# A change to a kernel

A Trainium2 kernel in Tile for eight cores. Each change is traced through the code before it is run; then its result is given, and at the end why.

## The inputs

From the reference program:

~~~python
kernel_name = 'mk_hybrid_d1_jaxref_r8_4b864a'
~~~

The reference program's inputs, by name, type and shape, before any split over the cores:

~~~text
L0_attn_a_hidden_states: bfloat16 [32, 256, 128]
L0_attn_a_Wq: bfloat16 [128, 128]
L0_attn_a_bq: bfloat16 [128]
L0_attn_a_Wk: bfloat16 [128, 128]
L0_attn_a_bk: bfloat16 [128]
L0_attn_a_Wv: bfloat16 [128, 128]
L0_attn_a_bv: bfloat16 [128]
L0_attn_a_rel_bias: bfloat16 [32, 16]
L0_attn_b_qkv_proj: bfloat16 [384, 128]
L0_attn_b_qkv_bias: bfloat16 [384]
L0_attn_b_out_proj: bfloat16 [128, 128]
L0_attn_b_out_bias: bfloat16 [128]
L0_ffn_sg: bfloat16 [352, 128]
L0_ffn_su: bfloat16 [352, 128]
L0_ffn_sd: bfloat16 [128, 352]
L0_ffn_rg: bfloat16 [7, 352, 128]
L0_ffn_ru: bfloat16 [7, 352, 128]
L0_ffn_rd: bfloat16 [7, 128, 352]
L0_ffn_wr: bfloat16 [7, 128]
L0_ffn_rb: bfloat16 [7]
~~~

## The kernel

This version passes the check below. Parts that the changes do not touch are left out, as marked.

~~~python
import numpy as np
import ml_dtypes
import concourse.bass as bass
import concourse.tile as tile
from concourse import mybir
from contextlib import ExitStack
BF = mybir.dt.bfloat16
F16 = mybir.dt.float16
F32 = mybir.dt.float32
ACT = mybir.ActivationFunctionType
ALU = mybir.AluOpType
AX = mybir.AxisListType
PSUM = bass.MemoryType.PSUM
# ... lines 14 to 17 left out
def _bucket_onehot():
    n = np.arange(384) - 127
    nn = np.maximum(n, 0)
    ns = np.maximum(nn, 1).astype(np.float32)
    large = 16 + (np.log(ns / 16).astype(np.float32) / np.float32(np.log(2.0)) * 16).astype(np.int32)
    large = np.minimum(large, 31)
    bucket = np.where(nn < 16, nn, large)
    oh = np.zeros((32, 384), np.float32)
    oh[bucket, np.arange(384)] = 1.0
    oh[0, :] -= 1.0
    return oh
def _const_table():
# ... lines 30 to 33 left out
    def add(name, arr):
        nonlocal pos
        full = np.zeros((128, arr.shape[1]), np.float32)
        full[:arr.shape[0]] = arr
        cols[name] = (pos, pos + arr.shape[1])
        pos += arr.shape[1]
        parts.append(full)
# ... lines 41 to 47 stand in the diff
        for k in range(2):
            sel[32 * r + k, k, :] = 1.0
    add("hones", (p[:, None] // 8 == np.arange(16)[None, :]))
    add("sel", sel.reshape(128, 256))
    return np.concatenate(parts, 1), cols
def kernel(tc, ins, outs):
    nc = tc.nc
    out = outs[0]
    I = {k.replace("L0_", ""): v for k, v in ins.items()}
    with ExitStack() as es:
        cp = es.enter_context(tc.tile_pool(name="const", bufs=1))
        wp = es.enter_context(tc.tile_pool(name="work", bufs=2))
        sp = es.enter_context(tc.tile_pool(name="small", bufs=4))
        tiles = {}
        def T(name, shape, dt):
            if name not in tiles:
                tiles[name] = cp.tile(shape, dt, name=name)
            return tiles[name]
        xin = I["attn_a_hidden_states"]
        x_bf = T("x_bf", [128, 2, 2, 2, 128], BF)
        cst, col = _const_table()
        cdram = nc.inline_tensor(cst.astype(np.float16), name="ctab")
        idram = nc.inline_tensor(np.eye(128).astype(ml_dtypes.bfloat16), name="itab")
        ctab = T("ctab_sb", [128, cst.shape[1]], F16)
        identb = T("identb", [128, 128], BF)
        relb = T("relb", [32, 16], BF)
        wqkv = T("wqkv", [128, 3, 128], BF)
        bqk = T("bqk", [128, 2], BF)
        bv_bc = T("bv_bc", [128, 128], BF)
        rb_bc = T("rb_bc", [128, 7], BF)
        bo_bc = T("bo_bc", [128, 128], BF)
        wr_n = T("wr_n", [7, 128], BF)
        def load_x(eng, b):
            eng.dma_start(out=x_bf[:, b // 2, :, b % 2, :], in_=xin[b].rearrange("(t p) h -> p t h", p=128))
        load_x(nc.sync, 0)
        load_x(nc.scalar, 1)
        nc.sync.dma_start(out=relb[:], in_=I["attn_a_rel_bias"][:, :])
        nc.scalar.dma_start(out=ctab[:], in_=cdram[:, :])
        load_x(nc.sync, 2)
        load_x(nc.scalar, 3)
        nc.sync.dma_start(out=wqkv[:, 1, :], in_=I["attn_a_Wk"][:, :])
        nc.scalar.dma_start(out=wqkv[:, 0, :], in_=I["attn_a_Wq"][:, :])
        nc.sync.dma_start(out=bqk[:, 1:2], in_=I["attn_a_bk"].rearrange("(p o) -> p o", o=1))
        nc.sync.dma_start(out=bqk[:, 0:1], in_=I["attn_a_bq"].rearrange("(p o) -> p o", o=1))
        nc.sync.dma_start(out=wqkv[:, 2, :], in_=I["attn_a_Wv"][:, :])
        nc.gpsimd.dma_start(out=bv_bc[:], in_=I["attn_a_bv"].rearrange("(o h) -> o h", o=1).broadcast_to([128, 128]))
        nc.gpsimd.dma_start(out=identb[:], in_=idram[:, :])
        nc.gpsimd.dma_start(out=rb_bc[:], in_=I["ffn_rb"].rearrange("(o h) -> o h", o=1).broadcast_to([128, 7]))
        nc.gpsimd.dma_start(out=bo_bc[:], in_=I["attn_b_out_bias"].rearrange("(o h) -> o h", o=1).broadcast_to([128, 128]))
        def C(name, rows=128):
# ... lines 98 to 103 stand in the diff
        maskJ = T("maskJ", [128, 4], F32)
        nc.vector.tensor_copy(out=maskJ[:], in_=C("maskJ"))
        rb_f = T("rb_f", [128, 7], F32)
# ... lines 107 to 114 stand in the diff
        woT = T("woT", [128, 128], BF)
        dnat = T("dnat", [128, 22, 128], BF)
        dT = T("dT", [128, 22, 128], BF)
        def load_weights(after):
            L = []
            tr = lambda o, i: L.append(nc.sync.dma_start_transpose(out=o, in_=i))
            ld = lambda o, i: L.append(nc.sync.dma_start(out=o, in_=i))
            R = I["ffn_rd"]
            S = I["ffn_sd"]
            ld(wr_n[:], I["ffn_wr"][:, :])
            tr(gT[:, 0:1, :], I["ffn_sg"][:, :])
            tr(gT[:, 1:8, :].rearrange("h e i -> h (e i)").unsqueeze(1), I["ffn_rg"].rearrange("e i h -> (e i) h"))
            tr(uT[:, 0:1, :], I["ffn_su"][:, :])
            tr(uT[:, 1:8, :].rearrange("h e i -> h (e i)").unsqueeze(1), I["ffn_ru"].rearrange("e i h -> (e i) h"))
            ld(dnat[:, 0:2, :].rearrange("p a b -> p (a b)"), S[:, 0:256])
            ld(dnat[:, 2:16, :].rearrange("p (e c) i -> p e (c i)", c=2), R[:, :, 0:256].rearrange("e h i -> h e i"))
            ld(dnat[:, 16:20, 64:128], R[0:7:2, :, 256:320].rearrange("e h i -> h e i"))
            ld(dnat[:, 17:20, 0:64], R[1:7:2, :, 256:320].rearrange("e h i -> h e i"))
            ld(dnat[:, 16, 0:64], S[:, 256:320])
            for k in range(1, 4):
                ld(dnat[:, 20:22, 32 * k:32 * k + 32], R[k - 1:7:4, :, 320:352].rearrange("e h i -> h e i"))
            ld(dnat[:, 20, 0:32], S[:, 320:352])
            ld(dnat[:, 21, 0:32], R[3, :, 320:352])
            tr(wbT[:].unsqueeze(1), I["attn_b_qkv_proj"][:, :])
# ... lines 139 to 145 stand in the diff
        bbn = T("bbn", [128, 3], BF)
        won = T("won", [128, 128], BF)
        wrT = T("wrT", [128, 7], BF)
        Vt = T("Vt", [128, 2, 2, 2, 16, 9], F16)
        nc.gpsimd.memset(Vt[:, :, :, :, :, 8:9], 1.0)
        drams = []
        wtp = [[T(f"wtp{a}{b}", [128, 4, 128], F16) for b in range(2)] for a in range(2)]
        Vbd = [T(f"Vbd{a}", [128, 16, 4, 32], F16) for a in range(2)]
        bnd = T("bnd", [128, 4, 2, 16], BF)
        def bound(ps, tag, q, k, c):
            pn = ps.tile([128, 2, 4, 16], F32, name="pn", tag=tag)
            for i, src in enumerate((q, k)):
                sq = wp.tile([128, 512], BF, name="sq", tag="sq")
                nc.gpsimd.tensor_tensor(out=sq[:], in0=src, in1=src, op=ALU.mult)
                for t in range(4):
# ... lines 161 to 168 stand in the diff
                    nc.vector.bn_stats(out=st[:, i, :], in_=src(g + i))
                for i in range(2):
                    nc.vector.bn_aggr(out=mv[:, i, :], in_=st[:, i, :])
# ... lines 172 to 192 stand in the diff
            mx = sp.tile([128, 4, 8], F32, name="mx", tag="mx")
            for t in range(4):
                nc.vector.max(out=mx[:, t, :], in_=lg[:, t, :])
            df = sp.tile([128, 4], F32, name="df", tag="df")
            nc.vector.tensor_tensor(out=df[:], in0=mx[:, :, 0], in1=mx[:, :, 1], op=ALU.subtract)
            th = sp.tile([128, 4], F32, name="th", tag="th")
            nc.scalar.activation(out=th[:], in_=df[:], func=ACT.Tanh, scale=0.5)
            k1 = sp.tile([128, 4, 8], F32, name="k1", tag="k1")
# ... lines 201 to 217 stand in the diff
                drams.append(wd)
                nc.sync.dma_start(out=wd[:, :], in_=wT[:])
                wb = wp.tile([128, 7, 512], F16, name="wball", tag="wball", bufs=1)
                wda = wd[:, :]
                for (e0, e1) in ((0, 3), (3, 7)):
# ... lines 223 to 249 stand in the diff
                nc.tensor.matmul(dst[:], lhsT=w[:, ci // 2, ci % 2 * 128:ci % 2 * 128 + 128], rhs=xs(ci // 2))
                return
            n, e0, i0 = (2, 2 * (ci - 16), 256) if ci < 20 else (4, 4 * (ci - 20), 320)
# ... lines 253 to 268 stand in the diff
                up(u, uT, ci, xu)
                sg = wp.tile([128, 512], F16, name="sg", tag="sg", bufs=6)
                nc.scalar.activation(out=sg[:], in_=g[:], func=ACT.Silu)
                hh = wp.tile([128, 512], F16, name="hh", tag="hh", bufs=4)
                nc.vector.tensor_tensor(out=hh[:], in0=sg[:], in1=u[:], op=ALU.mult)
# ... lines 274 to 287 stand in the diff
        xnT = T("xnT", [128, 2, 512], F16)
        QT = T("QT", [128, 2, 2, 2, 128], F16)
        Km = T("Km", [128, 4, 2, 2, 2, 128], F16)
        x2s = [T(f"x2s{h}", [128, 4, 128], F32) for h in range(2)]
        x2r = [T(f"x2r{h}", [128, 4, 128], F32) for h in range(2)]
        x3 = T("x3", [128, 8, 128], F32)
        y = T("y", [128, 2, 4, 128], BF)
        bot = T("bot", [128, 128], F32)
        bbf = T("bbf", [128, 3], F32)
        gath = nc.dram_tensor("gath", [32, 256, 128], BF)
        f2 = lambda a: a.rearrange("p a b -> p (a b)")
        jobs = [(wrT[:], [wr_n[:]])]
        for c0 in range(0, 22, 8):
# ... lines 301 to 319 stand in the diff
                nc.vector.tensor_copy(out=xnT[:, bp, :], in_=pt[:])
                pk = ps0.tile([128, 512], F32, name="pk", tag="b")
                nc.tensor.matmul(pk[:], lhsT=wqkv[:, 1, :], rhs=xnT[:, bp, :])
                kb = wp.tile([128, 512], F16, name="kb", tag="kb")
                nc.scalar.activation(out=kb[:], in_=pk[:], func=ACT.Identity, bias=bqkf[:, 1:2])
                pq = ps0.tile([128, 512], F32, name="pq", tag="b")
# ... lines 326 to 328 left out
                for j in range(4):
                    nc.vector.tensor_scalar_mul(out=Km[:, j, bp].rearrange("p a b f -> p (a b f)"), in0=kb[:], scalar1=maskJ[:, j:j + 1])
                pv = ps0.tile([128, 512], F32, name="pvv", tag="b")
                for t in range(4):
# ... lines 333 to 357 stand in the diff
                    h = 4 * r + j
                    if bp not in pvt:
                        pvt[bp] = [psM.tile([128, 2, 16, 9], F32, name="pvo", tag="acc"), 0]
                    o, cnt = pvt[bp]
# ... lines 362 to 368 stand in the diff
                        rc = sp.tile([128, 2, 16], F32, name="rc", tag="rc")
                        nc.vector.reciprocal(out=rc[:], in_=o[:, :, :, 8])
                        at = wp.tile([128, 2, 16, 8], F32, name="at", tag="at")
                        nc.vector.tensor_tensor(out=at[:], in0=o[:, :, :, 0:8],
# ... lines 373 to 384 stand in the diff
                            rs = slice(32 * r, 32 * r + 32)
# ... lines 386 to 398 stand in the diff
                    for i, (bp, r, j) in enumerate(grp):
                        rs = slice(32 * r, 32 * r + 32)
                        for bb in range(2):
                            sq = psS.tile([128, 2, 128], F32, name="sq_", tag="sc")
# ... lines 403 to 413 stand in the diff
                            pq_ = wp.tile([128, 2, 128], BF, name="pq_", tag="pq_")
                            nc.scalar.activation(out=pq_[:], in_=sq[:], func=ACT.Exp, bias=nm[:])
                            pp = psM.tile([128, 2, 128], BF, name="pp", tag="m")
                            for kc in range(2):
# ... lines 418 to 476 stand in the diff
                    e2 = wp.tile([128, 16, 32], BF, name="e2", tag="e2")
                    nc.scalar.activation(out=e2[:], in_=e1[:], func=ACT.Exp)
                    e3 = wp.tile([128, 16, 32], BF, name="e3", tag="e3")
# ... lines 480 to 506 stand in the diff
                for q in range(4):
                    inc = cc.remote_dma_broadcast_einops(gv[hf, q], y[:, hf, q, :], remote_sem=cc.sems[q], repeat="R (t p) f -> S t R p f",
                                                         sizes={"t": 8, "p": 16})
                    rows = lambda a: a.rearrange("(t b) (h n) f -> b h t n f", b=4, h=2)[q, hf]
                    cc.wait_inc(cc.sems[q], inc, acquire=[rows(gath[:, :, :])])
# ... lines 512 to 547 stand in the diff
~~~

## The check

Each version is built for the chip and then run in the instruction-level simulator with its race detector on. The run must end, and the outputs must be finite and agree with the reference within bounds. A version can fail by a data race, a semaphore race, a deadlock, NaN or inf, wrong values, a read of memory that it has not written, or a refusal by the build. The simulator fills memory that was never written with NaN and refuses most reads of bytes that still belong to an earlier tile. Tile gives a tile its slot at its first write; tiles of one tag take their slots in the order in which the code first writes them, while other ready work may be reordered; a deadlock over slots is found when the kernel is built.

## Change 1, to the kernel above

~~~diff
--- before.py
+++ after.py
@@ -41,7 +41,10 @@
     add("ident", np.eye(128))
     add("maskJ", np.stack([(p % 32) // 8 == j for j in range(4)], 1).astype(np.float32))
     add("flip", np.eye(128)[::-1])
-    add("onehot", _bucket_onehot())
+    oh = _bucket_onehot()
+    add("onehot", oh)
+    add("oh31", np.repeat(oh[:, 382:383], 128, 1))
+    add("ohc", oh[:, 128:192] - oh[:, 382:383])
     add("onesB", (p[:, None] // 32 == (np.arange(32)[None, :] // 8)).astype(np.float32))
     sel = np.zeros((128, 2, 128), np.float32)
     for r in range(4):
@@ -98,6 +101,7 @@
             a, b = col[name]
             return ctab[0:rows, a:b]
         ident, flip, onehot, onesB, hones = C("ident"), C("flip"), C("onehot", 32), C("onesB"), C("hones")
+        oh31, ohc = C("oh31", 32), C("ohc", 32)
         sel = C("sel").rearrange("p (k c) -> p k c", k=2)
         bqkf = T("bqkf", [128, 2], F32)
         nc.vector.tensor_copy(out=bqkf[:], in_=bqk[:])
@@ -107,8 +111,10 @@
         nc.gpsimd.tensor_copy(out=rb_f[:], in_=rb_bc[:])
         negh = T("negh", [128, 8], F32)
         nc.gpsimd.memset(negh[:], -0.5)
-        toep = T("toep", [128, 4, 4, 256], F16)
-        fdram = nc.dram_tensor("fdram", [16, 384], F16)
+        toep = T("toep", [128, 4, 4, 128], F16)
+        toc = T("toc", [32, 4, 4, 32], F16)
+        ec = T("ec", [128, 16], F32)
+        Vx = T("Vx", [128, 2, 2, 16, 9], F16)
         gT = T("gT", [128, 8, 352], BF)
         uT = T("uT", [128, 8, 352], BF)
         wbT = T("wbT", [128, 384], BF)
@@ -139,7 +145,8 @@
             tr(woT[:].unsqueeze(1), I["attn_b_out_proj"][:, :])
             ld(bbn[:], I["attn_b_qkv_bias"].rearrange("(i c) -> i c", c=3))
             for x in L:
-                order(x, after)
+                if after is not None:
+                    order(x, after)
         def order(later, earlier):
             tc.add_manual_dep(later.ins, earlier.ins.name, mybir.DependencyInfo(mybir.DependencyClass.NoSync, mybir.DependencyReason.DATA),
                               reason="queue order")
@@ -161,8 +168,9 @@
                     nc.tensor.matmul(pn[:, i, t, :], lhsT=sq[:, t * 128:(t + 1) * 128], rhs=hones, start=(i == 0 and t == 0), stop=True,
                                      skip_group_check=True)
             nc.vector.tensor_reduce(out=bnd[:, c], in_=pn[:].rearrange("p a t h -> p a h t"), axis=AX.X, op=ALU.max)
-        def layernorm(src, n, dst, eng=None):
-            for g in range(0, n, 2):
+        def ln_steps(src, tiles, dst, eng=None):
+            done = []
+            for g in tiles[::2]:
                 st = sp.tile([128, 2, 6], F32, name="ln_st", tag="ln_st")
                 mv = sp.tile([128, 2, 2], F32, name="ln_mv", tag="ln_mv")
                 for i in range(2):
@@ -172,21 +180,35 @@
                 rs = sp.tile([128, 2], F32, name="ln_rs", tag="ln_rs")
                 ve = sp.tile([128, 2], F32, name="ln_ve", tag="ln_ve")
                 nc.vector.tensor_scalar_add(out=ve[:], in0=mv[:, :, 1], scalar1=1e-5)
-                nc.gpsimd.tensor_tensor(out=rs[:], in0=ve[:], in1=negh[:, 0:2], op=ALU.pow)
+                pw = nc.gpsimd.tensor_tensor(out=rs[:], in0=ve[:], in1=negh[:, 0:2], op=ALU.pow)
+                done.append((g, mv, rs))
+                yield pw
+            for (g, mv, rs) in done:
                 for i in range(2):
                     (eng or nc.vector).tensor_scalar(out=dst[:, g + i, :], in0=src(g + i), scalar1=mv[:, i, 0:1], scalar2=rs[:, i:i + 1],
-                                            op0=ALU.subtract, op1=ALU.mult)
-        def ffn_prep(which, hf, xsrc, pm, tg, nd, by_dma=False):
+                                                     op0=ALU.subtract, op1=ALU.mult)
+                yield None
+        def ffn_prep(which, hf, xsrc, ready, pm, nd, by_dma=False):
             xnt = wp.tile([128, 4, 128], F16, name="xnt", tag="xnt")
-            layernorm(lambda i: xsrc[:, hf * 4 + i, :], 4, xnt, nc.gpsimd if by_dma else None)
-            pt = pm.tile([128, 4, 128], F16, name="ptf", tag=tg)
+            src = lambda i: xsrc[:, hf * 4 + i, :]
+            for pr in range(2):
+                while not ready(pr):
+                    yield
+                for _ in ln_steps(src, [2 * pr, 2 * pr + 1], xnt, nc.gpsimd if by_dma else None):
+                    yield
+            pt = pm.tile([128, 4, 128], F16, name="ptf", tag="m")
             for t in range(4):
                 nc.tensor.transpose(pt[:, t, :], xnt[:, t, :], ident)
+            yield
             xT = wp.tile([128, 512], F16, name="xT", tag="xT")
             nc.vector.tensor_copy(out=xT[:], in_=pt[:].rearrange("p a b -> p (a b)"))
-            pl = pm.tile([128, 4, 7], F32, name="pl", tag=tg)
+            xw = wp.tile([128, 8, 512], F16, name="xw", tag="xw")
+            st[which, hf] = (xT, xw, [0])
+            yield
+            pl = pm.tile([128, 4, 7], F32, name="pl", tag="m")
             for t in range(4):
                 nc.tensor.matmul(pl[:, t, :], lhsT=xT[:, t * 128:(t + 1) * 128], rhs=wrT[:], start=(t == 0), stop=True, skip_group_check=True)
+            yield
             lg = sp.tile([128, 4, 8], F32, name="lg", tag="lg")
             nc.vector.memset(lg[:, :, 7:8], -1e30)
             nc.vector.tensor_tensor(out=lg[:, :, 0:7], in0=pl[:], in1=rb_f[:].unsqueeze(1).broadcast_to([128, 4, 7]), op=ALU.add)
@@ -201,17 +223,19 @@
             nc.vector.tensor_tensor(out=k1[:], in0=lg[:], in1=mx[:, :, 0:1].broadcast_to([128, 4, 8]), op=ALU.is_ge)
             k2 = sp.tile([128, 4, 8], F32, name="k2", tag="k2")
             nc.vector.tensor_tensor(out=k2[:], in0=lg[:], in1=mx[:, :, 1:2].broadcast_to([128, 4, 8]), op=ALU.is_ge)
+            yield
             w2 = sp.tile([128, 4], F32, name="w2", tag="w2")
             nc.vector.tensor_scalar(out=w2[:], in0=th[:], scalar1=-0.5, scalar2=0.5, op0=ALU.mult, op1=ALU.add)
             nc.vector.tensor_tensor(out=k1[:], in0=k1[:], in1=th[:].unsqueeze(2).broadcast_to([128, 4, 8]), op=ALU.mult)
             nc.vector.tensor_tensor(out=k2[:], in0=k2[:], in1=w2[:].unsqueeze(2).broadcast_to([128, 4, 8]), op=ALU.mult)
-            xw = wp.tile([128, 8, 512], F16, name="xw", tag="xw")
             if by_dma:
                 wc = sp.tile([128, 4, 8], F16, name="wc", tag="wc")
                 nc.vector.tensor_tensor(out=wc[:], in0=k1[:], in1=k2[:], op=ALU.add)
-                pw = pm.tile([8, 4, 128], F16, name="pwT", tag=tg)
+                yield
+                pw = pm.tile([8, 4, 128], F16, name="pwT", tag="m")
                 for t in range(4):
                     nc.tensor.transpose(pw[:, t, :], wc[:, t, :], ident)
+                yield
                 wT = wp.tile([8, 512], F16, name="wT8", tag="wT8")
                 nc.vector.tensor_copy(out=wT[:], in_=pw[:].rearrange("p a b -> p (a b)"))
                 wd = nc.dram_tensor(f"wd{which}{hf}{int(len(drams))}", [8, 512], F16)
@@ -223,27 +247,39 @@
                     nc.sync.dma_start(out=wb[:, e0:e1, :], in_=bass.AP(wda.tensor, wda.offset + 512 * e0, [[0, 128], [1, 512 * (e1 - e0)]]))
                 for i in range(7):
                     nc.gpsimd.tensor_tensor(out=xw[:, i + 1, :], in0=xT[:], in1=wb[:, i, :], op=ALU.mult)
-                return xT, xw
+                st[which, hf][2][0] = 7
+                return
             wt = wtp[which][hf]
             nc.vector.tensor_tensor(out=wt[:].rearrange("p t (r k) -> p t k r", r=4)[:, :, 0:2, :],
                                     in0=k1[:].rearrange("p t (k r) -> p t k r", k=2),
                                     in1=k2[:].rearrange("p t (k r) -> p t k r", k=2), op=ALU.add)
-            pw = pm.tile([128, 4, 128], F16, name="pwT", tag=tg)
+            yield
+            pw = pm.tile([128, 4, 128], F16, name="pwT", tag="m")
             for t in range(4):
                 nc.tensor.transpose(pw[:, t, :], wt[:, t, :], ident)
+            yield
             wT = wp.tile([128, 512], F16, name="wT", tag="wT")
             nc.vector.tensor_copy(out=wT[:], in_=pw[:].rearrange("p a b -> p (a b)"))
+            pbs = {}
+            def bcast(i):
+                r, k = i % 4, i // 4
+                pbs[i] = pm.tile([128, 512], F32, name="pb", tag="m")
+                nc.tensor.matmul(pbs[i][:], lhsT=sel[32 * r:32 * r + 32, k, :], rhs=wT[32 * r:32 * r + 32, :], tile_position=(32 * r, 0))
+            yield
+            bcast(0)
+            bcast(1)
+            yield
             for i in range(7):
-                r, k = i % 4, i // 4
-                pb = pm.tile([128, 512], F32, name="pb", tag=tg)
-                nc.tensor.matmul(pb[:], lhsT=sel[32 * r:32 * r + 32, k, :], rhs=wT[32 * r:32 * r + 32, :], tile_position=(32 * r, 0))
+                if i < 5:
+                    bcast(i + 2)
                 if i < nd:
-                    nc.vector.tensor_tensor(out=xw[:, i + 1, :], in0=xT[:], in1=pb[:], op=ALU.mult)
+                    nc.vector.tensor_tensor(out=xw[:, i + 1, :], in0=xT[:], in1=pbs[i][:], op=ALU.mult)
                 else:
                     wb = wp.tile([128, 512], F16, name="wb", tag="wb")
-                    nc.scalar.copy(out=wb[:], in_=pb[:])
+                    nc.scalar.copy(out=wb[:], in_=pbs[i][:])
                     nc.gpsimd.tensor_tensor(out=xw[:, i + 1, :], in0=xT[:], in1=wb[:], op=ALU.mult)
-            return xT, xw
+                st[which, hf][2][0] = i + 1
+                yield
         CHUNKS = [0, 1, 2, 3, 4, 5, 16, 6, 7, 17, 8, 9, 20, 10, 11, 18, 12, 13, 14, 15, 19, 21]
         def up(dst, w, ci, xs):
             if ci < 16:
@@ -253,16 +289,20 @@
             m = 128 // n
             for k in range(n):
                 nc.tensor.matmul(dst[m * k:m * k + m, :], lhsT=w[:, e0 + k, i0:i0 + m], rhs=xs(e0 + k), tile_position=(0, m * k))
-        def ffn_half(hf, xsrc, st, dst, pg, po):
-            xT, xw = st
+        def ffn_half(which, hf, xsrc, dst, pg, po, bg):
+            xT, xw, have = st[which, hf]
             xu = lambda e: xT[:] if e == 0 else xw[:, e, :]
             acc = po.tile([128, 4, 128], F32, name="acc", tag="acc")
             pend = []
+            top = lambda ci: ci // 2 if ci < 16 else 2 * (ci - 16) + 1 if ci < 20 else 4 * (ci - 20) + 3
             def down(ci, hh):
                 for t in range(4):
                     nc.tensor.matmul(acc[:, t, :], lhsT=hh[:, t * 128:(t + 1) * 128], rhs=dT[:, ci, :],
                                      start=(ci == CHUNKS[0] and t == 0), stop=True, skip_group_check=True)
             for ci in CHUNKS:
+                bg()
+                while have[0] < top(ci):
+                    bg()
                 g = pg.tile([128, 512], F32, name="g", tag="g")
                 up(g, gT, ci, lambda e: xT[:])
                 u = pg.tile([128, 512], F32, name="u", tag="u")
@@ -274,14 +314,10 @@
                 pend.append((ci, hh))
                 if len(pend) > 2:
                     down(*pend.pop(0))
-                yield
             while pend:
+                bg()
                 down(*pend.pop(0))
             nc.vector.tensor_tensor(out=dst, in0=acc[:], in1=xsrc[:, hf * 4:hf * 4 + 4, :], op=ALU.add)
-        def run(gen, events):
-            for i, _ in enumerate(gen):
-                for f in events.get(i, ()):
-                    f()
         xn = T("xn", [128, 2, 2, 2, 128], F16)
         xres = T("xres", [128, 2, 4, 128], F32)
         x1 = T("x1", [128, 8, 128], F32)
@@ -301,19 +337,25 @@
             c1 = min(22, c0 + 8)
             jobs.append((dT[:, c0:c1, :].rearrange("p a b -> p (a b)"), [dnat[:, i, :] for i in range(c0, c1)]))
         with tc.tile_pool(name="ps0", bufs=2, space=PSUM) as ps0:
-            pf = ps0.tile([16, 384], F32, name="pf", tag="a")
-            nc.tensor.matmul(pf[:], lhsT=relb[:], rhs=onehot)
-            fsb = T("fsb", [16, 384], F16)
-            nc.scalar.copy(out=fsb[:], in_=pf[:])
-            nc.sync.dma_start(out=fdram[:, :], in_=fsb[:])
-            fa = fdram[:, :]
-            for j in range(4):
-                tl = nc.sync.dma_start(out=toep[:, :, j, :], in_=bass.AP(fa.tensor, fa.offset + 384 * j, [[1, 128], [4 * 384, 4], [1, 256]]))
-            load_weights(tl)
+            for c in range(4):
+                pf = ps0.tile([128, 32, 16], F32, name="pf", tag="t")
+                for q in range(32):
+                    nc.tensor.matmul(pf[:, q, :], lhsT=onehot[:, c * 32 + q:c * 32 + q + 128], rhs=relb[:], start=(q == 0), stop=True,
+                                     skip_group_check=True)
+                nc.scalar.copy(out=toep[:, :, :, c * 32:c * 32 + 32].rearrange("p r j q -> p q (r j)"), in_=pf[:])
+            pf = ps0.tile([32, 32, 16], F32, name="pfc", tag="t")
+            for q in range(32):
+                nc.tensor.matmul(pf[:, q, :], lhsT=ohc[:, q:q + 32], rhs=relb[:], start=(q == 0), stop=True, skip_group_check=True)
+            nc.scalar.copy(out=toc[:].rearrange("p r j q -> p q (r j)"), in_=pf[:])
+            pe = ps0.tile([128, 16], F32, name="pe", tag="t")
+            nc.tensor.matmul(pe[:], lhsT=oh31, rhs=relb[:])
+            nc.scalar.activation(out=ec[:], in_=pe[:], func=ACT.Exp)
             kbs = []
+            last_pow = None
             for bp in range(2):
                 xv = x_bf[:, bp].rearrange("p a b f -> p (a b) f")
-                layernorm(lambda i: xv[:, i, :], 4, xn[:, bp].rearrange("p a b f -> p (a b) f"))
+                for pw in ln_steps(lambda i: xv[:, i, :], [0, 1, 2, 3], xn[:, bp].rearrange("p a b f -> p (a b) f")):
+                    last_pow = pw or last_pow
                 pt = ps0.tile([128, 512], F16, name="pt", tag="a")
                 for t in range(4):
                     nc.tensor.transpose(pt[:, t * 128:(t + 1) * 128], xn[:, bp, t // 2, t % 2, :], ident)
@@ -333,25 +375,30 @@
                     nc.tensor.matmul(pv[:, t * 128:(t + 1) * 128], lhsT=xnT[:, bp, t * 128:(t + 1) * 128], rhs=wqkv[:, 2, :])
                 nc.scalar.copy(out=Vt[:, bp, :, :, :, 0:8].rearrange("p a b h d -> p (a b) h d"), in_=pv[:].rearrange("p (t h d) -> p t h d", t=4, h=16))
                 kbs.append(kb)
-            for b in range(4):
-                for hf in range(2):
-                    nc.gpsimd.tensor_tensor(out=xres[:, hf, b, :], in0=x_bf[:, b // 2, hf, b % 2, :], in1=bv_bc[:], op=ALU.add)
+                nc.vector.tensor_tensor(out=Vx[:, bp], in0=Vt[:, bp, 0], in1=ec[:].unsqueeze(1).unsqueeze(3).broadcast_to([128, 2, 16, 9]),
+                                        op=ALU.mult)
+            load_weights(None)
+            for hf in range(2):
+                for b in range(4):
+                    order(nc.gpsimd.tensor_tensor(out=xres[:, hf, b, :], in0=x_bf[:, b // 2, hf, b % 2, :], in1=bv_bc[:], op=ALU.add), last_pow)
             for a in range(2):
                 for b in range(2):
-                    nc.gpsimd.memset(wtp[a][b][:], 0.0)
-                nc.gpsimd.memset(Vbd[a][:], 0.0)
-        def run_job(pm):
-            dst, srcs = jobs.pop(0)
-            pw = pm.tile([128, 1024], BF, name="pw", tag="m")
-            o = 0
-            for s in srcs:
-                n = s.shape[0]
-                nc.tensor.transpose(pw[:, o:o + n], s, identb[0:n, 0:n])
-                o += n
-            nc.vector.tensor_copy(out=dst, in_=pw[:, 0:o])
-        def attn_a(hf, safe, psS, psM, per_group):
+                    order(nc.gpsimd.memset(wtp[a][b][:], 0.0), last_pow)
+                order(nc.gpsimd.memset(Vbd[a][:], 0.0), last_pow)
+        def weight_jobs(pm):
+            for dst, srcs in jobs:
+                pw = pm.tile([128, 1024], BF, name="pw", tag="m")
+                o = 0
+                for s in srcs:
+                    n = s.shape[0]
+                    nc.tensor.transpose(pw[:, o:o + n], s, identb[0:n, 0:n])
+                    o += n
+                yield
+                nc.vector.tensor_copy(out=dst, in_=pw[:, 0:o])
+                yield
+        def attn_a(hf, safe, psS, psM, bg):
             banks = [(bp, r, j) for bp in range(2) for j in range(4) for r in range(4)]
-            groups = [banks[i:i + 3] for i in range(0, 32, 3)]
+            groups = [banks[i:i + 2] for i in range(0, 32, 2)]
             pvt = {}
             def emit_pv(grp, pt_):
                 for i, (bp, r, j) in enumerate(grp):
@@ -362,7 +409,8 @@
                     for bb in range(2):
                         for kc in range(2):
                             c0 = bb * 256 + (1 - kc) * 128
-                            nc.tensor.matmul(o[:, bb, h, :], lhsT=pt_[:, i, c0:c0 + 128], rhs=Vt[:, bp, kc, bb, h, :],
+                            v = Vx[:, bp, bb, h, :] if hf == 1 and kc == 0 and not safe else Vt[:, bp, kc, bb, h, :]
+                            nc.tensor.matmul(o[:, bb, h, :], lhsT=pt_[:, i, c0:c0 + 128], rhs=v,
                                              start=(cnt == 0 and bb == 0 and kc == 0), stop=True, skip_group_check=True)
                     pvt[bp][1] += 1
                     if pvt[bp][1] == 16:
@@ -373,12 +421,13 @@
                                                 in1=rc[:].unsqueeze(3).broadcast_to([128, 2, 16, 8]), op=ALU.mult)
                         nc.vector.tensor_tensor(out=x1[:, hf * 4 + 2 * bp:hf * 4 + 2 * bp + 2, :], in0=at[:].rearrange("p a h d -> p a (h d)"),
                                                 in1=xres[:, hf, 2 * bp:2 * bp + 2, :], op=ALU.add)
+                        x1_ready.add((hf, bp))
             prev = None
             for grp in groups:
                 n = len(grp)
-                pT = wp.tile([128, 3, 512], BF, name="pT", tag="pT")
+                pT = wp.tile([128, 2, 512], BF, name="pT", tag="pT", bufs=3)
                 if not safe:
-                    sc = psS.tile([128, 3, 512], F32, name="sc", tag="sc")
+                    sc = psS.tile([128, 2, 512], F32, name="sc", tag="sc")
                     for u in range(4):
                         bb, kc = u // 2, 1 - u % 2
                         for i, (bp, r, j) in enumerate(grp):
@@ -386,13 +435,16 @@
                             nc.tensor.matmul(sc[:, i, u * 128:u * 128 + 128], lhsT=Km[rs, j, bp, kc, bb, :], rhs=QT[rs, bp, hf, bb, :],
                                              start=(u == 0), stop=False, tile_position=(32 * r, 0), skip_group_check=True)
                     for i, (bp, r, j) in enumerate(grp):
-                        c0, w = (128, 128) if hf == 0 else (0, 256)
-                        nc.tensor.matmul(sc[:, i, :].rearrange("p (b c) -> p b c", b=2)[:, :, c0:c0 + w], lhsT=flip,
-                                         rhs=toep[:, r, j, 0:w].unsqueeze(1).broadcast_to([128, 2, w]), start=False, stop=True, skip_group_check=True)
+                        sv = sc[:, i, :].rearrange("p (b c) -> p b c", b=2)
+                        if hf == 1:
+                            nc.tensor.matmul(sv[:, :, 128:160], lhsT=flip[0:32, :], rhs=toc[:, r, j, :].unsqueeze(1).broadcast_to([32, 2, 32]),
+                                             start=False, stop=False, tile_position=(0, 0), skip_group_check=True)
+                        c0 = 128 * (1 - hf)
+                        nc.tensor.matmul(sv[:, :, c0:c0 + 128], lhsT=flip, rhs=toep[:, r, j, :].unsqueeze(1).broadcast_to([128, 2, 128]),
+                                         start=False, stop=True, skip_group_check=True)
+                    nc.scalar.activation(out=pT[:, 0:n, :], in_=sc[:, 0:n, :], func=ACT.Exp)
                     if prev is not None:
                         emit_pv(*prev)
-                    per_group(psM)
-                    nc.scalar.activation(out=pT[:, 0:n, :], in_=sc[:, 0:n, :], func=ACT.Exp)
                 else:
                     if prev is not None:
                         emit_pv(*prev)
@@ -403,11 +455,13 @@
                             for kc in range(2):
                                 nc.tensor.matmul(sq[:, kc, :], lhsT=QT[rs, bp, hf, bb, :], rhs=Km[rs, j, bp, kc, bb, :],
                                                  start=(kc == 0), stop=False, tile_position=(32 * r, 0), skip_group_check=True)
-                            if hf == 0:
-                                nc.tensor.matmul(sq[:, 0, :], lhsT=toep[:, r, j, 0:128], rhs=flip, start=False, stop=True, skip_group_check=True)
-                            else:
-                                nc.tensor.matmul(sq[:, 1, :], lhsT=toep[:, r, j, 0:128], rhs=flip, start=False, stop=True, skip_group_check=True)
-                                nc.tensor.matmul(sq[:, 0, :], lhsT=toep[:, r, j, 128:256], rhs=flip, start=False, stop=True, skip_group_check=True)
+                            if hf == 1:
+                                h = 4 * r + j
+                                nc.tensor.matmul(sq[:, 0, :], lhsT=tocp[:, r, j, :], rhs=flip[0:32, :], start=False, stop=False, tile_position=(0, 0),
+                                                 skip_group_check=True)
+                                nc.tensor.matmul(sq[:, 0, :], lhsT=oh31, rhs=relb[:, h:h + 1].broadcast_to([32, 128]), start=False, stop=False,
+                                                 tile_position=(0, 0), skip_group_check=True)
+                            nc.tensor.matmul(sq[:, hf, :], lhsT=toep[:, r, j, :], rhs=flip, start=False, stop=True, skip_group_check=True)
                             nm = sp.tile([128, 1], F32, name="nm", tag="nm")
                             nc.vector.tensor_reduce(out=nm[:], in_=sq[:], axis=AX.XY, op=ALU.max)
                             nc.vector.tensor_scalar_mul(out=nm[:], in0=nm[:], scalar1=-1.0)
@@ -418,59 +472,67 @@
                                 nc.tensor.transpose(pp[:, 1 - kc, :], pq_[:, kc, :], identb[:])
                             nc.vector.tensor_copy(out=pT[:, i, bb * 256:bb * 256 + 256], in_=pp[:].rearrange("p a b -> p (a b)"))
                 prev = (grp, pT)
+                bg()
+            bg()
             emit_pv(*prev)
         def all_to_all(hf):
             with tc.collective(replica_groups=GROUPS, shared_outs=[x2r[hf][:]], sems=1) as cc:
                 (recv,) = cc.sems
                 inc = cc.remote_dma_broadcast_einops(x2r[hf][:], x2s[hf][:], remote_sem=recv, rearrange="R (S p) t f -> S (R p) t f")
                 cc.wait_inc(recv, inc, acquire=[x2r[hf][:]])
-        def attn_b(hf, safe, ps, tg, psM):
+        def attn_b(hf, safe, psM, extra):
+            mt = lambda shape, dt, name: psM.tile(shape, dt, name=name, tag="m")
             xb = wp.tile([128, 4, 128], F16, name="xb", tag="xnt")
-            layernorm(lambda i: x2r[hf][:, i, :], 4, xb)
-            ptb = ps.tile([128, 4, 128], F16, name="ptb", tag=tg)
+            for _ in ln_steps(lambda i: x2r[hf][:, i, :], [0, 1, 2, 3], xb):
+                yield
+            ptb = mt([128, 4, 128], F16, "ptb")
             for t in range(4):
                 nc.tensor.transpose(ptb[:, t, :], xb[:, t, :], ident)
-            xbT = wp.tile([128, 512], F16, name="xbT", tag="xT")
+            yield
+            xbT = wp.tile([128, 512], F16, name="xbT", tag="xbT")
             nc.vector.tensor_copy(out=xbT[:], in_=f2(ptb[:]))
             xbn = xbT[:].rearrange("h (l n) -> h l n", n=16)
+            yield
             QTb = wp.tile([128, 32, 16], F16, name="QTb", tag="QTb")
             Kb = wp.tile([128, 32, 16], F16, name="Kb", tag="Kb")
             Xm = wp.tile([128, 4, 32, 16], F16, name="Xm", tag="Xm")
-            pk = ps.tile([128, 512], F32, name="pkb", tag=tg)
+            pk = mt([128, 512], F32, "pkb")
             nc.tensor.matmul(pk[:], lhsT=wbT[:, 1:384:3], rhs=xbT[:])
+            pq = mt([128, 512], F32, "pqb")
+            nc.tensor.matmul(pq[:], lhsT=wbT[:, 0:384:3], rhs=xbT[:])
+            yield
             nc.scalar.activation(out=f2(Kb[:]), in_=pk[:], func=ACT.Identity, bias=bbf[:, 1:2])
-            pq = ps.tile([128, 512], F32, name="pqb", tag=tg)
-            nc.tensor.matmul(pq[:], lhsT=wbT[:, 0:384:3], rhs=xbT[:])
             nc.vector.tensor_scalar(out=f2(QTb[:]), in0=pq[:], scalar1=bbf[:, 0:1], scalar2=SCALE, op0=ALU.add, op1=ALU.mult)
-            for j in range(4):
-                nc.vector.tensor_scalar_mul(out=Xm[:, j], in0=(QTb if safe else Kb)[:], scalar1=maskJ[:, j:j + 1])
-            XmV = Xm[:].rearrange("p j l n -> p (j l) n")
+            yield
             wv = wbT[:, 2:384:3].rearrange("e (r j d) -> e j r d", r=4, j=4)
-            PT = wp.tile([128, 4, 32, 16], BF, name="PT", tag="PT")
-            pv = ps.tile([128, 16, 4, 8], F32, name="pvb", tag=tg)
+            pv = mt([128, 16, 4, 8], F32, "pvb")
             for i in range(16):
                 for j in range(4):
                     nc.tensor.matmul(pv[32 * j:32 * j + 32, i], lhsT=xbn[:, :, i], rhs=wv[:, j], tile_position=(0, 32 * j),
                                      start=(i == 0), stop=True, skip_group_check=True)
             for j in range(4):
-                js = slice(32 * j, 32 * j + 32)
-                nc.vector.tensor_copy(out=Vbd[hf][js, :, :, 8 * j:8 * j + 8], in_=pv[js])
-            exps = []
-            for r in range(4):
-                rs = slice(32 * r, 32 * r + 32)
-                p_, t_ = (psM, "m") if r == 2 else (ps, tg)
-                s_ = p_.tile([128, 32, 16], F32, name="sb", tag=t_)
+                nc.vector.tensor_scalar_mul(out=Xm[:, j], in0=(QTb if safe else Kb)[:], scalar1=maskJ[:, j:j + 1])
+                if j == 1:
+                    yield
+            XmV = Xm[:].rearrange("p j l n -> p (j l) n")
+            yield
+            PT = wp.tile([128, 4, 32, 16], BF, name="PT", tag="PT")
+            sr = {}
+            def scores(rr):
+                for r in rr:
+                    sr[r] = mt([128, 32, 16], F32, "sb") if r != 3 or extra is None else extra()
                 for n in range(16):
-                    mm = nc.tensor.matmul(s_[:, :, n], lhsT=XmV[rs, :, n], rhs=(Kb if safe else QTb)[rs, :, n],
-                                     tile_position=(32 * r, 0), start=(n == 0), stop=True, skip_group_check=True)
-                if not safe:
-                    exps.append(nc.scalar.activation(out=PT[:, r], in_=s_[:], func=ACT.Exp))
-                    if r == 2:
-                        tc.add_manual_dep(exps[0].ins, mm.ins.name, mybir.DependencyInfo(mybir.DependencyClass.Sync, mybir.DependencyReason.DATA),
-                                          reason="one run of Exp")
-                else:
+                    for r in rr:
+                        rs = slice(32 * r, 32 * r + 32)
+                        nc.tensor.matmul(sr[r][:, :, n], lhsT=XmV[rs, :, n], rhs=(Kb if safe else QTb)[rs, :, n],
+                                         tile_position=(32 * r, 0), start=(n == 0), stop=True, skip_group_check=True)
+            def exps(rr):
+                for r in rr:
+                    if not safe:
+                        nc.scalar.activation(out=PT[:, r], in_=sr[r][:], func=ACT.Exp)
+                        continue
                     mx_ = sp.tile([128, 16], F32, name="mxb", tag="mxb")
-                    sv = s_[:].rearrange("p m n -> p n m")
+                    sv = sr[r][:].rearrange("p m n -> p n m")
                     nc.vector.tensor_reduce(out=mx_[:], in_=sv, axis=AX.X, op=ALU.max)
                     e1 = wp.tile([128, 16, 32], F32, name="e1", tag="e1")
                     nc.vector.tensor_tensor(out=e1[:], in0=sv, in1=mx_[:].unsqueeze(2).broadcast_to([128, 16, 32]), op=ALU.subtract)
@@ -480,27 +542,56 @@
                     for n in range(16):
                         nc.vector.transpose(out=e3[:, n, :], in_=e2[:, n, :])
                     nc.vector.tensor_copy(out=PT[:, r].rearrange("p l n -> p n l"), in_=e3[:])
+            vb = lambda j: nc.vector.tensor_copy(out=Vbd[hf][32 * j:32 * j + 32, :, :, 8 * j:8 * j + 8], in_=pv[32 * j:32 * j + 32])
+            if extra is None:
+                scores([0, 1])
+                vb(0)
+                vb(1)
+                yield
+                exps([0, 1])
+                vb(2)
+                vb(3)
+                yield
+                scores([2, 3])
+                yield
+                exps([2, 3])
+            else:
+                vb(0)
+                vb(1)
+                yield
+                vb(2)
+                vb(3)
+                scores([0, 1, 2, 3])
+                exps([0, 1, 2, 3])
+            yield
             if not safe:
-                bound(ps, tg, f2(QTb[:]), f2(Kb[:]), 2 + hf)
-            po_ = psM.tile([128, 32, 16], F32, name="pob", tag="m")
-            pd = ps.tile([128, 512], F32, name="pdb", tag=tg)
-            for r in range(4):
-                rs = slice(32 * r, 32 * r + 32)
-                nc.tensor.matmul(pd[rs, :], lhsT=onesB, rhs=f2(PT[:, r]), tile_position=(0, 32 * r))
-                for n in range(16):
-                    nc.tensor.matmul(po_[rs, :, n], lhsT=Vbd[hf][:, n, r, :], rhs=PT[:, r, :, n], tile_position=(0, 32 * r),
-                                     start=(n == 0), stop=True, skip_group_check=True)
-            rec = wp.tile([128, 512], F32, name="rec", tag="rec")
-            nc.vector.reciprocal(out=rec[:], in_=pd[:])
-            outT = wp.tile([128, 512], F16, name="outT", tag="outT")
-            nc.vector.tensor_tensor(out=outT[:], in0=f2(po_[:]), in1=rec[:], op=ALU.mult)
+                bound(psM, "m", f2(QTb[:]), f2(Kb[:]), 2 + hf)
             x2b = wp.tile([128, 4, 128], F32, name="x2b", tag="x2b")
             for t in range(4):
                 nc.gpsimd.tensor_tensor(out=x2b[:, t, :], in0=x2r[hf][:, t, :], in1=bot[:], op=ALU.add)
-            px = ps.tile([128, 4, 128], F32, name="px", tag=tg)
+            yield
+            pd = mt([128, 512], F32, "pdb")
+            for r in range(4):
+                nc.tensor.matmul(pd[32 * r:32 * r + 32, :], lhsT=onesB, rhs=f2(PT[:, r]), tile_position=(0, 32 * r))
+            yield
+            rec = wp.tile([128, 512], F32, name="rec", tag="rec")
+            nc.vector.reciprocal(out=rec[:], in_=pd[:])
+            po_ = mt([128, 32, 16], F32, "pob")
+            for n in range(16):
+                for r in range(4):
+                    nc.tensor.matmul(po_[32 * r:32 * r + 32, :, n], lhsT=Vbd[hf][:, n, r, :], rhs=PT[:, r, :, n], tile_position=(0, 32 * r),
+                                     start=(n == 0), stop=True, skip_group_check=True)
+            yield
+            outT = wp.tile([128, 512], F16, name="outT", tag="outT")
+            nc.vector.tensor_tensor(out=outT[:], in0=f2(po_[:]), in1=rec[:], op=ALU.mult)
+            yield
+            px = mt([128, 4, 128], F32, "px")
             for i in range(4):
                 nc.tensor.matmul(px[:, i, :], lhsT=outT[:, i * 128:(i + 1) * 128], rhs=woT[:])
+            yield
             nc.vector.tensor_tensor(out=x3[:, hf * 4:hf * 4 + 4, :], in0=px[:], in1=x2b[:], op=ALU.add)
+            x3_ready.add(hf)
+            yield
         def gather_out(hf):
             gv = gath[:, :, :].rearrange("(t b) (h r p) f -> h b t r p f", b=4, h=2, r=8)
             with tc.collective(replica_groups=GROUPS, shared_outs=[gath[:, hf * 128:hf * 128 + 128, :]], sems=4) as cc:
@@ -512,36 +603,86 @@
             for q in range(4):
                 rows = lambda a: a.rearrange("(t b) (h n) f -> b h t n f", b=4, h=2)[q, hf]
                 nc.sync.dma_start(out=rows(out[:, :, :]), in_=rows(gath[:, :, :]))
+        st = {}
+        x1_ready = set()
+        x3_ready = set()
+        def late_consts(psM):
+            for bp in range(2):
+                bound(psM, "m", QT[:, bp].rearrange("p a b f -> p (a b f)"), kbs[bp][:], bp)
+                yield
+            nc.vector.tensor_copy(out=bbf[:], in_=bbn[:])
+            pbo = psM.tile([128, 128], F32, name="pbo", tag="m")
+            nc.tensor.matmul(pbo[:], lhsT=bbn[:, 2:3].broadcast_to([128, 128]), rhs=woT[:])
+            yield
+            nc.vector.tensor_tensor(out=bot[:], in0=pbo[:], in1=bo_bc[:], op=ALU.add)
+            yield
         def forward(safe):
             k = int(safe)
-            with tc.tile_pool(name=f"psM{k}", bufs=1, space=PSUM) as psM:
-                def per_group(pm):
-                    if jobs:
-                        run_job(pm)
-                st = {}
-                with tc.tile_pool(name=f"psS{k}", bufs=2, space=PSUM) as psS:
-                    attn_a(0, safe, psS, psM, per_group)
-                    st[0, 0] = ffn_prep(0, 0, x1, psM, "m", 7)
-                    attn_a(1, safe, psS, psM, per_group)
+            st.clear()
+            x1_ready.clear()
+            x3_ready.clear()
+            queue = []
+            def bg(n=1):
+                for _ in range(n):
+                    while queue:
+                        try:
+                            next(queue[0])
+                            break
+                        except StopIteration:
+                            queue.pop(0)
+            def finish(gen):
+                while any(g is gen for g in queue):
+                    bg()
+            def add(gen):
+                queue.append(gen)
+                return gen
+            with ExitStack() as fs:
+                psM = fs.enter_context(tc.tile_pool(name=f"psM{k}", bufs=3, space=PSUM))
+                psA = fs.enter_context(tc.tile_pool(name=f"psA{k}", bufs=1, space=PSUM))
+                class Both:
+                    def tile(self, shape, dt, name, tag):
+                        return (psA if tag == "acc" else psM).tile(shape, dt, name=name, tag=tag)
+                ps = Both()
+                ones = lambda: bg(1)
+                twos = lambda: bg(2)
+                sc_pool = lambda i: tc.tile_pool(name=f"psS{k}{i}", bufs=2, space=PSUM, reuse_waits="tile")
+                gu_pool = lambda i: tc.tile_pool(name=f"pg{k}{i}", bufs=2, space=PSUM, reuse_waits="tile")
+                with sc_pool(0) as psS:
                     if not safe:
-                        for bp in range(2):
-                            bound(psM, "m", QT[:, bp].rearrange("p a b f -> p (a b f)"), kbs[bp][:], bp)
-                        nc.vector.tensor_copy(out=bbf[:], in_=bbn[:])
-                        pbo = psM.tile([128, 128], F32, name="pbo", tag="m")
-                        nc.tensor.matmul(pbo[:], lhsT=bbn[:, 2:3].broadcast_to([128, 128]), rhs=woT[:])
-                        nc.vector.tensor_tensor(out=bot[:], in0=pbo[:], in1=bo_bc[:], op=ALU.add)
-                def prep(key, *a, **kw):
-                    st[key] = ffn_prep(*key, *a, **kw)
-                with tc.tile_pool(name=f"pg{k}", bufs=2, space=PSUM) as pg:
-                    run(ffn_half(0, x1, st[0, 0], x2s[0][:], pg, psM),
-                        {4: [lambda: prep((0, 1), x1, pg, "s", 3, by_dma=True)]})
-                    all_to_all(0)
-                    run(ffn_half(1, x1, st[0, 1], x2s[1][:], pg, psM),
-                        {4: [lambda: attn_b(0, safe, pg, "s", psM)], 20: [lambda: prep((1, 0), x3, pg, "s", 3)]})
+                        add(weight_jobs(ps))
+                        add(late_consts(ps))
+                    p = ffn_prep(0, 0, x1, lambda pr: (0, pr) in x1_ready, ps, 3)
+                    add(p)
+                    attn_a(0, safe, psS, ps, ones)
+                while (0, 0) not in st:
+                    bg()
+                with gu_pool(0) as pg:
+                    ffn_half(0, 0, x1, x2s[0][:], pg, ps, ones)
+                finish(p)
+                all_to_all(0)
+                with sc_pool(1) as psS:
+                    b0 = add(attn_b(0, safe, ps, None))
+                    add(ffn_prep(1, 0, x3, lambda pr: 0 in x3_ready, ps, 7))
+                    attn_a(1, safe, psS, ps, lambda: bg(3))
+                    while queue:
+                        bg()
+                add(ffn_prep(0, 1, x1, lambda pr: (1, pr) in x1_ready, ps, 3))
+                while (0, 1) not in st:
+                    bg()
+                with gu_pool(1) as pg:
+                    ffn_half(0, 1, x1, x2s[1][:], pg, ps, twos)
+                    while queue:
+                        bg()
                     all_to_all(1)
-                    run(ffn_half(0, x3, st[1, 0], y[:, 0], pg, psM),
-                        {1: [lambda: attn_b(1, safe, pg, "s", psM)], 10: [lambda: prep((1, 1), x3, pg, "s", 3, by_dma=True)]})
+                    def s3():
+                        return pg.tile([128, 32, 16], F32, name="sb3", tag="g")
+                    add(attn_b(1, safe, ps, s3))
+                    add(ffn_prep(1, 1, x3, lambda pr: 1 in x3_ready, ps, 3, by_dma=True))
+                    ffn_half(1, 0, x3, y[:, 0], pg, ps, twos)
+                    while queue:
+                        bg()
                     gather_out(0)
-                    run(ffn_half(1, x3, st[1, 1], y[:, 1], pg, psM), {})
+                    ffn_half(1, 1, x3, y[:, 1], pg, ps, ones)
                     gather_out(1)
-        forward(False)
+        with tc.manual_schedule(engines={mybir.EngineType.PE, mybir.EngineType.Activation, mybir.EngineType.DVE}):
+            forward(False)
~~~

### Trace

1. The diff, hunk by hunk.
 - Table: adds `oh31` (128 columns) and `ohc` (64 columns).
 - `toep` shrinks to 128 columns. `toc`, `ec` and `Vx` are new, and `fdram` goes.
 - `load_weights` may skip its ordering.
 - `layernorm` becomes the generator `ln_steps`; `ffn_prep` becomes a generator with `st` and `have`; `bcast` holds several `pb` tiles of tag "m".
 - `ffn_half` calls `bg()` instead of yielding.
 - Setup: bias tiles come from matmuls in ps0 tag "t"; Pool memsets are ordered after `last_pow`.
 - `attn_a`: groups of 2, `pT` bufs 3, `sc` of two banks, a new `toc` matmul, `Vx` as rhs. The safe branch names `tocp`.
 - `attn_b`: a generator on tag "m", optionally taking one "g" slot.
 - `forward`: a queue, pools psM(3), psA(1), psS/pg, and `manual_schedule` for PE, Activation and DVE.

2. Is the new bias equal to the old one? Old: `toep[p,r,j,w] = f[4r+j, p+w]`. New: `lhsT=onehot[:, c*32+q:c*32+q+128]` gives row m of column q the value f[c*32+q+m], and the copy's "p q (r j)" puts head 4r+j in place. The highest column is 127+127=254, inside 384. Each pf is 32*16*4 = 2048 bytes, one bank. `start=(q == 0)` clears the bits once and later columns overwrite. This agrees for w below 128.

3. What replaces w = 128..255? The index 128+q+p means distance p+q+1. The bucket is 16+log2(n/16)*16, which reaches 31 at n=31, so p ≥ 32 or q ≥ 32 gives the constant f[382]. `ohc[:, q:q+32]` ends at 63 of 64 and gives f[128+q+p]-f[382]. `flip[0:32,:]` sends p to key 127-p, as the full flip does. Columns 128:160 are kc=0 for each batch (odd u means kc=0). The values close.

4. Is the constant restored? `pe` has f[382] for each head on every partition, and `ec` is its Exp. `Vx[:, bp]` is `Vt[:, bp, 0]` times `ec`, including the ones column, so numerator and denominator both scale. `emit_pv` uses it only for `hf == 1 and kc == 0`. The Pool memset of the ones and the ACT copy of `pv` both precede the DVE multiply in the code. Closed.

5. Banks: ps0 has a, b and t at two each, 6. In forward, psM 3 + psA 1 + psS 2*2 = 8, or pg (g, u) 2*2 with the same four, 8. Closed.

6. With program order forced on three engines, can tag "m" deadlock? Only `queue[0]` advances, so one generator holds "m". In `bcast`, trip i=0 has pb 0, 1 and 2 live: 3 slots. Trip 1 asks for pb 3, whose slot waits for the reader of pb 0, traced earlier. On trip 4 `bcast(6)` waits for pb 3's reader; trips 5 and 6 request nothing. Closed.

7. `attn_b` with `extra is None`: pk, pq, pv fill three slots. Scores 0 and 1 take those of pk and pq, read earlier. Scores 2 and 3 follow `vb(3)` and `exps([0, 1])`. With `extra`, all four `vb` precede the scores, which use three "m" slots and one "g" slot. `exps` follows in the same step, before the next `g`. pd, po_ and px each need a tile whose reader stands earlier. Closed.

8. "acc" has one slot. Groups of two split 16 banks of bp=0 into 8 groups with no straddle. `at` reads `o` before bp=1 first writes. `ffn_half` starts after `attn_a`. Closed. `hh`: three live at most of four. `xT`/`xw`: (0,0), (1,0), (0,1), (1,1); at the fourth, (0,1) has ended and only (1,0) is live, so a slot is free.

9. Can a Python wait spin forever? `have` reaches 7 in both paths. `top(16)=1`, `top(20)=3`, `top(21)=7`. (1,1) is drained by `while queue` before its half. x1_ready and x3_ready are set by code that is traced. `attn_a(0)` makes 17 `bg` calls, and weight jobs (8) and constants (4) use 12 of them; the rest drains after. `tocp` has no binding, but only `forward(False)` runs. Closed.

10. SBUF: `toep` loses 4 KiB and `fsb` goes; `xbT` adds 2 KiB, `Vx` about 1.1 KiB, `toc` 1 KiB, the table 384 bytes. The net change is small.

11. Which row tiles write a bank of `sc`? Km matmuls write bank i with `tile_position=(32 * r, 0)`. Then for hf=1 comes `flip[0:32, :]` with `tile_position=(0, 0)` into the same bank, `start=False`. Group (r=0, r=1): bank 0 sees row tile 0 and then row tile 0. Bank 1's `toc` matmul comes after bank 0's 128-row flip, which occupies every row group. That group closes.

12. Group (r=2, r=3): u=3 writes bank 0 columns 384:512 from row tile 64, then bank 1 from row tile 96. The next matmul is `toc` for i=0, from row tile 0 into bank 0 columns 128:160 and 384:416. No full-row matmul stands between. The middle group (bp=0, j=2, r=2,3) and the last (bp=1, j=3, r=2,3) repeat this. The second range is also the same bytes as the u=3 output.

13. Does anything separate them? The Trainium skill's PSUM page says that different row tiles may not access one bank at the same time, that software must synchronise them, and that overlap raises a collision or gives wrong sums. Its TensorE page says that matmuls on distinct row groups start about 4 ns apart and run together. Completion in issue order does not remove overlap in time. Both instructions are on PE, so the framework gives queue order only, which is not enough across row tiles. The old code went from row tile 32r straight to the 128-row flip, which overlaps it in rows, so this pair is new.

14. Other row-tiled writes: `scores` gives each r its own tile, and `bcast` gives each i its own `pb`, with a reader's wait before a slot is reused. The `pd` and `po_` matmuls use column tiles in distinct quadrants. In the branch that runs, only `sc` mixes row tiles.

15. Arithmetic, slots, banks and queue loops close. The fault found is step 12: writes from row tiles 64 and 0 to one bank with nothing between, in 8 of the 16 groups of `attn_a(1)`. Whether the race detector models overlap of PE row tiles is not shown, which leaves a real chance of passing. The forecast is a PSUM bank conflict in the second attention half.

Verdict before the run: it fails with a data race (chance of passing: 44 in 100).

### Result

The version failed with a data race.

~~~text
concourse.bass_interp.WorkerRaceCondition: Worker process crashed during simulation: 1 (exit code 1), 2 (exit code 1), 3 (exit code 1), 4 (exit code 1), 5 (exit code 1), 6 (exit code 1), 7 (exit code 1), 8 (exit code 1)
Worker 1 raised bass_rust.PsumBankConflict: PSUM bank conflict (core 0): PE WRITE(sc_1294) and the earlier PE WRITE(sc_1294) both use PSUM bank 5, partitions 0-31, and nothing orders them: the earlier instruction is PE instruction #1376 and engine PE is only synchronized with PE instructions through #1336. PSUM collision: two Tensor Engine matmuls from different row tiles (stationary operands at SBUF partitions 32 and 0, tiling mode 32x128) write the same PSUM bank quadrant (partitions 0-127 and 0-127) without ordering. The PE array runs different row tiles of one tiling mode concurrently; on  [cut]
Prior Instruction I-1302 :  PE Matmult out=[dt.float32@sc_1294_set+896:[[1024, 128], [1, 128]]] in=[dt.float16@QT_162_set+33152:[[1024, 32], [1, 128]], dt.float16@Km_163_set+131200:[[4096, 32], [1, 128]]] start_tensor_calc=False stop_tensor_calc=False tile_size=(32, 128) tile_position=(32, 0) ldweights=False  layer=timed_kernel
Current Instruction I-1305 :  PE Matmult out=[dt.float32@sc_1294_set+640:[[1024, 128], [256, 2], [1, 32]]] in=[dt.float16@toc_137_set+128:[[512, 32], [0, 2], [1, 32]], dt.float16@ctab_sb_104_set+132:[[1140, 32], [1, 128]]] start_tensor_calc=False stop_tensor_calc=False tile_size=(32, 128) tile_position=(0, 0) ldweights=False  layer=timed_kernel
Prior Instruction Traceback:
File "kernel.py", line 688, in kernel
forward(False)
File "kernel.py", line 666, in forward
attn_a(1, safe, psS, ps, lambda: bg(3))
File "kernel.py", line 435, in attn_a
nc.tensor.matmul(sc[:, i, u * 128:u * 128 + 128], lhsT=Km[rs, j, bp, kc, bb, :
~~~

## Trying a fix

Step 12's fault: prior `sc`+896 is bank 1, u=3, r=1, row tile 32; current `sc`+640 with `toc`+128 is bank 1's `toc` matmul, row tile 0. Contrary to step 11, bank 0's flip orders nothing for the checker. Repair: 128-row `toc`, zero from row 32; safe branch likewise, constant through `Vx`.

~~~diff
--- before.py
+++ after.py
@@ -45,5 +45,5 @@
     add("onehot", oh)
     add("oh31", np.repeat(oh[:, 382:383], 128, 1))
-    add("ohc", oh[:, 128:192] - oh[:, 382:383])
+    add("ohc", oh[:, 128:288] - oh[:, 382:383])
     add("onesB", (p[:, None] // 32 == (np.arange(32)[None, :] // 8)).astype(np.float32))
     sel = np.zeros((128, 2, 128), np.float32)
@@ -113,5 +113,5 @@
         nc.gpsimd.memset(negh[:], -0.5)
         toep = T("toep", [128, 4, 4, 128], F16)
-        toc = T("toc", [32, 4, 4, 32], F16)
+        toc = T("toc", [128, 4, 4, 32], F16)
         ec = T("ec", [128, 16], F32)
         Vx = T("Vx", [128, 2, 2, 16, 9], F16)
@@ -344,7 +344,7 @@
                                      skip_group_check=True)
                 nc.scalar.copy(out=toep[:, :, :, c * 32:c * 32 + 32].rearrange("p r j q -> p q (r j)"), in_=pf[:])
-            pf = ps0.tile([32, 32, 16], F32, name="pfc", tag="t")
+            pf = ps0.tile([128, 32, 16], F32, name="pfc", tag="t")
             for q in range(32):
-                nc.tensor.matmul(pf[:, q, :], lhsT=ohc[:, q:q + 32], rhs=relb[:], start=(q == 0), stop=True, skip_group_check=True)
+                nc.tensor.matmul(pf[:, q, :], lhsT=ohc[:, q:q + 128], rhs=relb[:], start=(q == 0), stop=True, skip_group_check=True)
             nc.scalar.copy(out=toc[:].rearrange("p r j q -> p q (r j)"), in_=pf[:])
             pe = ps0.tile([128, 16], F32, name="pe", tag="t")
@@ -410,5 +410,5 @@
                         for kc in range(2):
                             c0 = bb * 256 + (1 - kc) * 128
-                            v = Vx[:, bp, bb, h, :] if hf == 1 and kc == 0 and not safe else Vt[:, bp, kc, bb, h, :]
+                            v = Vx[:, bp, bb, h, :] if hf == 1 and kc == 0 else Vt[:, bp, kc, bb, h, :]
                             nc.tensor.matmul(o[:, bb, h, :], lhsT=pt_[:, i, c0:c0 + 128], rhs=v,
                                              start=(cnt == 0 and bb == 0 and kc == 0), stop=True, skip_group_check=True)
@@ -438,6 +438,6 @@
                         sv = sc[:, i, :].rearrange("p (b c) -> p b c", b=2)
                         if hf == 1:
-                            nc.tensor.matmul(sv[:, :, 128:160], lhsT=flip[0:32, :], rhs=toc[:, r, j, :].unsqueeze(1).broadcast_to([32, 2, 32]),
-                                             start=False, stop=False, tile_position=(0, 0), skip_group_check=True)
+                            nc.tensor.matmul(sv[:, :, 128:160], lhsT=flip, rhs=toc[:, r, j, :].unsqueeze(1).broadcast_to([128, 2, 32]),
+                                             start=False, stop=False, skip_group_check=True)
                         c0 = 128 * (1 - hf)
                         nc.tensor.matmul(sv[:, :, c0:c0 + 128], lhsT=flip, rhs=toep[:, r, j, :].unsqueeze(1).broadcast_to([128, 2, 128]),
@@ -457,9 +457,5 @@
                                                  start=(kc == 0), stop=False, tile_position=(32 * r, 0), skip_group_check=True)
                             if hf == 1:
-                                h = 4 * r + j
-                                nc.tensor.matmul(sq[:, 0, :], lhsT=tocp[:, r, j, :], rhs=flip[0:32, :], start=False, stop=False, tile_position=(0, 0),
-                                                 skip_group_check=True)
-                                nc.tensor.matmul(sq[:, 0, :], lhsT=oh31, rhs=relb[:, h:h + 1].broadcast_to([32, 128]), start=False, stop=False,
-                                                 tile_position=(0, 0), skip_group_check=True)
+                                nc.tensor.matmul(sq[0:32, 0, :], lhsT=toc[:, r, j, :], rhs=flip, start=False, stop=False, skip_group_check=True)
                             nc.tensor.matmul(sq[:, hf, :], lhsT=toep[:, r, j, :], rhs=flip, start=False, stop=True, skip_group_check=True)
                             nm = sp.tile([128, 1], F32, name="nm", tag="nm")
~~~

Each `toc` matmul now uses all 128 rows, like the flip matmul that followed the `Km` writes in the passing kernel. `ohc` needs 31+128=159 of 160 columns; distances from 33 up share bucket 31, so the added rows are exact zeros. `pf` still fills one bank, `toc` keeps its bytes per partition, and the table gains 192. The safe branch is not run. A later fault in the second attention half or the collectives may have been hidden. Chance of passing: 73 in 100.

The patched version passed the check.

The run confirms that the widened `toc` matmul no longer conflicts in `sc` and that the forecast's feared hidden fault did not show; the patched version was not run on a chip. This cures the fault. It gives up the 32-row contraction and 192 bytes of table per partition. The `safe` edits are unproven, since only `forward(False)` runs; there the maximum behind `nm` now leaves out the constant that `Vx` restores.

## Why change 1 failed

The deciding rule is in the message and on the Trainium skill's PSUM page: two row tiles of one tiling mode may not write one bank × quadrant unordered. Queue order on PE does not supply that order.

Before the change each bank of `sc` was written from one row tile of the 32-row mode, `32 * r`, and then only by full-row matmuls. That protected these lines.

A chip could be harmed too. The PSUM page measured error 1004 at four or more columns per matmul; the `toc` matmul wrote 64 and the Km matmul 128. This kernel's overlap on a chip is not run.

The trace in hindsight. The forecast was right. Steps 12 and 13 decided it, on the right line and rule.

Step 11 is false where it says "That group closes." The reported pair is in that group, and the full-row flip between its two writes does not order them for the checker.

Step 15's "8 of the 16 groups" follows from that error. In a group with r=0 and r=1 the second bank holds an unordered pair, and in one with r=2 and r=3 both banks do, so by the checker's rule all 16 groups of `attn_a(1)` were at fault; the run stopped at the first.

The failure settles step 15's doubt whether the detector models PE row tiles: it does. The pass of the patched version bears out the arithmetic of steps 2 to 4, with the added rows of `toc` zero. Step 9's unbound `tocp` had no part in the failure.

To carry over. When a matmul with fewer contraction rows is added to a PSUM bank × quadrant that other row tiles of its tiling mode write, check each pair of row tiles for a real wait, or let the added matmul use all 128 rows as the patch does; a full-row matmul between them did not count as one here.
